# A change to a kernel

A Trainium2 kernel in raw Bass. Each change is traced through the code before it is run; then its result is given, and at the end why.

## The inputs

From the reference program:

~~~python
kernel_name = 'mk_sandwich_d1_jaxref_r8_e66c07'
~~~

The reference program's inputs, by name, type and shape:

~~~text
L0_attn_x: float32 [16, 256, 128]
L0_attn_ln_g: float32 [128]
L0_attn_ln_b: float32 [128]
L0_attn_W_h: float32 [128, 512]
L0_attn_b_h: float32 [512]
L0_attn_W_qk: float32 [128, 128]
L0_attn_b_qk: float32 [128]
L0_attn_os_gamma: float32 [4, 128]
L0_attn_os_beta: float32 [4, 128]
L0_attn_rel_emb: float32 [32, 1]
L0_attn_W_out: float32 [256, 128]
L0_attn_b_out: float32 [128]
L0_ffn_w1_w: float32 [512, 128]
L0_ffn_w1_s: float32 [512]
L0_ffn_w2_w: float32 [512, 128]
L0_ffn_w2_s: float32 [512]
L0_ffn_h1_w: float32 [512, 512]
L0_ffn_h1_s: float32 [512]
L0_ffn_h2_w: float32 [512, 512]
L0_ffn_h2_s: float32 [512]
L0_ffn_w3_w: float32 [128, 512]
L0_ffn_w3_s: float32 [128]
~~~

## The kernel

This version passes the check below. Parts that the changes do not touch are left out, as marked.

~~~python
from contextlib import ExitStack
import numpy as np
import concourse.bass as bass
from concourse import mybir
P = 128
DIM = 128
HID = 256
FFN = 512
TOKENS = 4096
ROW = 256
GROUP = 32
CHUNK = 512
CHUNKS = TOKENS // CHUNK
TILES = CHUNK // P
ROWS = CHUNK // ROW
KF = FFN // P
KH = HID // P
BUCKETS = 32
# ... lines 19 to 22 left out
W1, W2, H1, H2, W3 = 0, FFN, 2 * FFN, 2 * FFN + KF * FFN, 2 * FFN + 2 * KF * FFN
FFN_COLS = W3 + KF * DIM
FFN_PIECES = [(W1, H1), (H1, H2), (H2, FFN_COLS)]
WV, WG, WQK, WOUT = 0, HID, 2 * HID, 2 * HID + DIM
ATT_COLS = WOUT + KH * DIM
C_LNG, C_LNB, C_BG, C_BQK, C_GAMMA, C_BETA = 0, 1, 2, 4, 5, 9
C_S1, C_S2, C_SH1, C_SH2, C_S3 = 13, 17, 21, 25, 29
# ... lines 30 to 36 stand in the diff
ALU = mybir.AluOpType
ACT = mybir.ActivationFunctionType
AX_X = mybir.AxisListType.X
def build(nc, x, att_w, ffn_w, vectors, bias_v, b_out, rel_emb, one_hot, own_keys, identity, out):
    ctx = ExitStack()
    with ctx:
        def sb(name, shape, dt=F32):
            return ctx.enter_context(nc.sbuf_tensor(name, shape, dt))
        def sem(name):
            return ctx.enter_context(nc.semaphore(name))
        att = sb("att", [P, ATT_COLS])
        att_hi = sb("att_hi", [P, WOUT], F32R)
        att_lo = sb("att_lo", [P, WOUT], F32R)
        ffn = sb("ffn", [P, FFN_COLS])
        ffn_hi = sb("ffn_hi", [P, FFN_COLS], F32R)
        ffn_lo = sb("ffn_lo", [P, FFN_COLS], F32R)
        vec = sb("vec", [P, VEC_COLS])
        ident = sb("ident", [P, P])
        hot = sb("hot", [BUCKETS, GROUP * GROUP])
        own_key = sb("own_key", [P, GROUP])
        rel = sb("rel", [BUCKETS, 1])
        rel_wide = sb("rel_wide", [BUCKETS, P])
# ... lines 59 to 75 left out
        x_in = sb("x_in", [P, TILES, DIM])
        x_res = sb("x_res", [P, TILES, DIM])
        x_norm = sb("x_norm", [P, TILES, DIM])
        x_norm_b = sb("x_norm_b", [P, TILES, DIM])
        x_hat = sb("x_hat", [P, TILES, DIM])
# ... lines 81 to 93 left out
        x1 = sb("x1", [P, TILES, DIM])
        x1_hat = sb("x1_hat", [P, TILES, DIM])
        x1_res = sb("x1_res", [P, TILES, DIM])
        x1t_hi = sb("x1t_hi", [P, CHUNK], F32R)
        x1t_lo = sb("x1t_lo", [P, CHUNK], F32R)
# ... lines 99 to 102 left out
        h0_hi = sb("h0_hi", [P, KF, CHUNK], F32R)
        h0_lo = sb("h0_lo", [P, KF, CHUNK], F32R)
        gelu_t = sb("gelu_t", [P, KF, CHUNK])
        att_g = gelu_t[:, 0:2, :].rearrange("p m n -> p (m n)")[:, 0:WOUT]
        g1_hi = sb("g1_hi", [P, KF, CHUNK], F32R)
        g1_lo = sb("g1_lo", [P, KF, CHUNK], F32R)
        g2_hi, g2_lo = h0_hi, h0_lo
# ... lines 110 to 126 stand in the diff
            sem("consts_set"), sem("att_scaled"), sem("att_rounded"), sem("att_split"))
        lnb_set, bias_ps, bias_added, bias_split = sem("lnb_set"), sem("bias_ps"), sem("bias_added"), sem("bias_split")
        rel_wide_set, rel_ps, rel_set, gqk_set = sem("rel_wide_set"), sem("rel_ps"), sem("rel_set"), sem("gqk_set")
        ffn_rounded, ffn_split, lo_summed, lo_ps, lo_total_set, lo_flag_set = (
            sem("ffn_rounded"), sem("ffn_split"), sem("lo_summed"), sem("lo_ps"), sem("lo_total_set"),
            sem("lo_flag_set"))
        bn_done = {n: sem(f"bn_done_{n}") for n in bn}
        mv_done = {n: sem(f"mv_done_{n}") for n in bn}
        arg_done = {n: sem(f"arg_done_{n}") for n in bn}
        rstd_done = {n: sem(f"rstd_done_{n}") for n in bn}
        x_normed, x_hat_set, norm_b_set = sem("x_normed"), sem("x_hat_set"), sem("norm_b_set")
        xt_ps, xt_hi_set, xt_lo_set = sem("xt_ps"), sem("xt_hi_set"), sem("xt_lo_set")
        qk_ps, v_ps, gate_ps = sem("qk_ps"), sem("v_ps"), sem("gate_ps")
        qk_set, v_set, gate_set = sem("qk_set"), sem("v_set"), sem("gate_set")
        lin_k_head, quad_heads, lin_q_head = sem("lin_k_head"), sem("quad_heads"), sem("lin_q_head")
        lin_k_ps, lin_k_set, kv_ps, kv_set = sem("lin_k_ps"), sem("lin_k_set"), sem("kv_ps"), sem("kv_set")
        sim_ps, sim_biased, attn_set = sem("sim_ps"), sem("sim_biased"), sem("attn_set")
        mix_ps, gated_set = sem("mix_ps"), sem("gated_set")
        proj_ps, y_att_set, y_hat_set, x1_set, x1_hat_set = (
            sem("proj_ps"), sem("y_att_set"), sem("y_hat_set"), sem("x1_set"), sem("x1_hat_set"))
        x1_kept, x1t_ps, x1t_hi_set, x1t_lo_set = (
            sem("x1_kept"), sem("x1t_ps"), sem("x1t_hi_set"), sem("x1t_lo_set"))
        w1_ps, w2_ps, silu_set = sem("w1_ps"), sem("w2_ps"), sem("silu_set")
        h0_set, h0_hi_set, h0_lo_set = sem("h0_set"), sem("h0_hi_set"), sem("h0_lo_set")
        h1_ps, g1_hi_set, g1_lo_set = sem("h1_ps"), sem("g1_hi_set"), sem("g1_lo_set")
        h2_ps, g2_hi_set, g2_lo_set = sem("h2_ps"), sem("g2_hi_set"), sem("g2_lo_set")
        w3_ps, z_set, z_tok_ps, z_hat_set, out_ready = (
            sem("w3_ps"), sem("z_set"), sem("z_tok_ps"), sem("z_hat_set"), sem("out_ready"))
# ... lines 155 to 158 left out
        def cols(t):
            return slice(t * P, (t + 1) * P)
        def flat(buffer):
# ... lines 162 to 172 stand in the diff
            def load_residual(i):
                if follows_another(i):
                    sp.wait_ge(x1_set, i)
                sp.dma_start(x_res[:, :, :], x_chunks[i]).then_inc(res_loaded, 16)
            def store(f):
# ... lines 178 to 191 stand in the diff
                load_x(i + 2)
                store(i - 1)
            load_residual(CHUNKS - 2)
            store(CHUNKS - 3)
            load_residual(CHUNKS - 1)
            store(CHUNKS - 2)
            for f, (s, tiles, b) in HALVES:
                sp.wait_ge(out_ready, f + 1)
                sp.dma_start(out_chunks[CHUNKS - 1][:, tiles[0]:tiles[-1] + 1, :],
                             y_out[:, tiles[0]:tiles[-1] + 1, :]).then_inc(out_free, 16)
            sp.wait_ge(out_free, 16 * (CHUNKS + 2))
        @block.tensor
        def _(pe):
            def turn_x_hat(i):
                pe.wait_ge(x_hat_set, i + 1)
                for t in range(TILES):
                    last = pe.transpose(bank[B_TURN][:, cols(t)], x_hat[:, t, :], ident[:, :])
                last.then_inc(xt_ps, 1)
            def project_qk(i, after_projection=True):
                pe.wait_ge(xt_hi_set, i + 1)
                pe.wait_ge(xt_lo_set, i + 1)
                if after_projection and follows_another(i):
                    pe.wait_ge(y_att_set, i)
                ps = bank[B_TOK][:, :]
                w = slice(WQK, WQK + DIM)
                pe.matmul(ps, att_hi[:, w], xt_hi[:, :], start=True, stop=False)
                pe.matmul(ps, att_hi[:, w], xt_lo[:, :], start=False, stop=False)
                pe.matmul(ps, att_lo[:, w], xt_hi[:, :], start=False, stop=True).then_inc(qk_ps, 1)
            def project_v(i, tiles=range(TILES)):
                w = slice(WV, WV + HID)
                for t in tiles:
                    ps = bank[B_V[t // 2]][:, (t % 2) * HID:(t % 2 + 1) * HID]
                    pe.matmul(ps, xt_hi[:, cols(t)], att_hi[:, w], start=True, stop=False)
                    pe.matmul(ps, xt_lo[:, cols(t)], att_hi[:, w], start=False, stop=False)
                    pe.matmul(ps, xt_hi[:, cols(t)], att_lo[:, w], start=False, stop=False)
                    last = pe.matmul(ps, ones_r[:, :], bias_rows[:, :], start=False, stop=True)
                    if t % 2:
                        last.then_inc(v_ps, 1)
# ... lines 230 to 241 left out
            def similarities(i):
                pe.wait_ge(quad_heads, i + 1)
                pe.wait_ge(gate_set, KH * i + 1)
                for t in range(TILES):
                    last = pe.matmul(bank[B_SIM][:, cols(t)], head_t[:, QUAD_K, cols(t)],
                                     head_t[:, QUAD_Q, cols(t)], start=True, stop=True)
                last.then_inc(sim_ps, 1)
            def keys_values(i):
                pe.wait_ge(lin_k_set, i + 1)
# ... lines 251 to 257 left out
            def mix(i):
                pe.wait_ge(attn_set, i + 1)
                for k in range(KH):
# ... lines 261 to 263 left out
                    if k == 0:
                        pe.wait_ge(kv_set, i + 1)
                        pe.wait_ge(lin_q_head, i + 1)
                    for r in range(ROWS):
                        last = pe.matmul(bank[B_GATE[k]][:, r * ROW:(r + 1) * ROW],
                                         lin_kv[:, r, k * P:(k + 1) * P],
                                         head_t[:, LIN_Q, r * ROW:(r + 1) * ROW],
                                         start=False, stop=(r == ROWS - 1))
                    last.then_inc(mix_ps, 1)
            def project_out(i):
                pe.wait_ge(gated_set, KH * i + KH)
                for t in range(TILES):
                    for k in range(KH):
                        last = pe.matmul(bank[B_TOK][:, cols(t)], gated_t[:, k, cols(t)],
                                         att[:, WOUT + k * DIM:WOUT + (k + 1) * DIM],
                                         start=(k == 0), stop=(k == KH - 1))
# ... lines 280 to 287 stand in the diff
                pe.matmul(ps, ffn_hi[:, w], hi, start=start, stop=False)
# ... lines 289 to 297 stand in the diff
                        if m >= 2 and at == W2:
# ... lines 299 to 329 stand in the diff
                    pe.wait_ge(g2_hi_set, KF * f + k + 1)
                    pe.wait_ge(g2_lo_set, KF * f + k + 1)
                    last = weigh(bank[b0 + B_LAST][:, s], W3 + k * DIM, g2_hi[:, k, s], g2_lo[:, k, s],
                                 k == 0, k == KF - 1, with_lo)
                if KF - 1 in blocks:
                    last.then_inc(w3_ps, 1)
            def turn_z(f, tiles, to_bank):
                pe.wait_ge(z_set, f + 1)
                for t in tiles:
                    last = pe.transpose(bank[to_bank][:, cols(t)], z_t[:, cols(t)], ident[:, :])
                last.then_inc(z_tok_ps, 1)
# ... lines 341 to 352 stand in the diff
                      start=True, stop=True).then_inc(bias_ps, 1)
            for k in range(KH + 1):
                last = pe.matmul(bank[B_BIAS][:, HID + k:HID + k + 1], att[:, WG + k * P:WG + (k + 1) * P],
                                 col(C_LNB), start=True, stop=True)
# ... lines 357 to 386 stand in the diff
                    pe.wait_ge(x1t_hi_set, f + 1)
                    pe.wait_ge(x1t_lo_set, f + 1)
                    gated_layer(f, with_lo)
                    project_out(i)
                    first_hidden_layer(f, with_lo)
# ... lines 392 to 431 stand in the diff
            has_lo = pe.value_load(lo_flag[0:1, 0:1], min_val=0, max_val=1)
            with pe.If(has_lo):
                steps(True)
# ... lines 435 to 437 left out
        def _(act):
            def activations_qk(i):
                act.wait_ge(qk_ps, i + 1)
                act.activation(qk_t[:, :], bank[B_TOK][:, :], ACT.Silu,
                               bias=bias_gqk[:, KH:KH + 1]).then_inc(qk_set, 1)
# ... lines 443 to 447 left out
            def copy_keys(i):
                act.wait_ge(lin_k_ps, i + 1)
                act.copy(flat(lin_k), bank[B_TURN][:, :]).then_inc(lin_k_set, 1)
# ... lines 451 to 455 left out
            def round_x_hat(i):
                act.wait_ge(xt_ps, i + 1)
                act.copy(xt_hi[:, :], bank[B_TURN][:, :]).then_inc(xt_hi_set, 1)
            def scale_kv(i):
                act.wait_ge(kv_ps, i + 1)
                act.mul(flat(lin_kv), bank[B_KV][:, :], 1.0 / ROW).then_inc(kv_set, 1)
            def round_ffn(p):
                a, b = FFN_PIECES[p]
                act.wait_ge(ffn_in[p], 16)
                act.copy(ffn_hi[:, a:b], ffn[:, a:b]).then_inc(ffn_rounded, 1)
            def sum_ffn_low(p):
                a, b = FFN_PIECES[p]
                act.wait_ge(ffn_split, p + 1)
                act.activation(ffn[:, a:b], ffn_lo[:, a:b].bitcast(F32), ACT.Abs,
# ... lines 470 to 476 stand in the diff
                    act.wait_ge(w1_ps, KF * f + m + 1)
                    act.activation(silu_t[:, m, s], bank[b0 + 2 * m % 4][:, s], ACT.Silu,
                                   scale=col(C_S1 + m)).then_inc(silu_set, 1)
            def gelus(f, ps_done, scale, hi, hi_set, part=WHOLE):
                s, tiles, b0 = part
                for m in range(KF):
# ... lines 483 to 485 left out
                    act.activation(hi[:, m, s], bank[b0 + m][:, s], ACT.Gelu,
                                   scale=col(scale + m)).then_inc(hi_set, 1)
            def scale_z(f, part=WHOLE):
                s, tiles, b0 = part
                act.wait_ge(w3_ps, f + 1)
                act.mul(z_t[:, s], bank[b0 + B_LAST][:, s], col(C_S3)).then_inc(z_set, 1)
            act.dma_start(rel[:, :], rel_emb).then_inc(rel_in, 16)
            act.dma_start(hot[:, :], one_hot).then_inc(rel_in, 16)
            act.dma_start(own_key[:, :], own_keys).then_inc(rel_in, 16)
# ... lines 495 to 500 left out
            act.copy(att_hi[:, :], att_g).then_inc(att_rounded, 1)
            round_x_hat(0)
            act.wait_ge(gqk_set, 1)
# ... lines 504 to 514 stand in the diff
            sum_ffn_low(0)
            copy_keys(1)
# ... lines 517 to 524 stand in the diff
                if ahead:
                    round_x_hat(i + 1)
# ... lines 527 to 543 stand in the diff
                gelus(f, h1_ps, C_SH1, g1_hi, g1_hi_set, part)
            for f, part in HALVES:
                gelus(f, h2_ps, C_SH2, g2_hi, g2_hi_set, part)
            for f, part in HALVES:
                scale_z(f, part)
        @block.vector
        def _(dve):
            def statistics(name, i, tile_of, tiles=range(TILES)):
                for t in tiles:
                    last = dve.bn_stats(bn[name][:, t, :], tile_of(t))
                last.then_inc(bn_done[name], 1)
                dve.wait_ge(bn_done[name], i + 1)
                dve.sem_inc(waits_passed, 1)
                for t in tiles:
                    last = dve.bn_aggr(mv[name][:, t, :], bn[name][:, t, :])
                last.then_inc(mv_done[name], 1)
            def normalize(name, to, tile_of, done, root=0, tiles=range(TILES)):
                for t in tiles:
                    last = dve.tensor_scalar(to[:, t, :], tile_of(t), mv[name][:, t, 0:1],
                                             rstd[name][:, root + t:root + t + 1],
                                             ALU.subtract, ALU.mult)
                last.then_inc(done, 1)
            def of(buffer):
                return lambda t: buffer[:, t, :]
# ... lines 568 to 582 stand in the diff
                                  ALU.subtract).then_inc(xt_lo_set, 1)
            def heads(i):
                dve.wait_ge(qk_set, i + 1)
                for h, done in ((LIN_K, lin_k_head), (QUAD_K, None), (QUAD_Q, quad_heads)):
                    last = dve.tensor_scalar(head_t[:, h, :], qk_t[:, :], col(C_GAMMA + h),
                                             col(C_BETA + h), ALU.mult, ALU.add)
                    if done is not None:
                        last.then_inc(done, 1)
            def attention(i):
                dve.wait_ge(sim_ps, i + 1)
                dve.scalar_tensor_tensor(sim_b[:, :, :], bank[B_SIM][:, :].rearrange("p (t q) -> p t q", q=P),
                                         1.0 / GROUP, rel_bias[:, :].unsqueeze(1).broadcast_to([P, TILES, P]),
                                         ALU.mult, ALU.add).then_inc(sim_biased, 1)
                dve.wait_ge(sim_biased, i + 1)
                dve.scalar_tensor_tensor(flat(attn), flat(sim_b), 0.0, flat(sim_b),
                                         ALU.max, ALU.mult).then_inc(attn_set, 1)
            def gate_mix(i):
                for k in range(KH):
                    dve.wait_ge(mix_ps, KH * i + k + 1)
                    dve.tensor_tensor(gated_t[:, k, :], bank[B_GATE[k]][:, :], gate_t[:, k, :],
                                      ALU.mult).then_inc(gated_set, 1)
            def add_x_norm(i):
                dve.wait_ge(proj_ps, i + 1)
                dve.wait_ge(norm_b_set, i + 1)
                dve.tensor_tensor(flat(y_att), bank[B_TOK][:, :], flat(x_norm_b),
                                  ALU.add).then_inc(y_att_set, 1)
                dve.wait_ge(y_att_set, i + 1)
                statistics("att", i, of(y_att))
            def y_normalize(i):
                dve.wait_ge(rstd_done["att"], i + 1)
                normalize("att", y_hat, of(y_att), y_hat_set)
            def add_x(i):
                dve.wait_ge(y_hat_set, i + 1)
                dve.wait_ge(res_loaded, 16 * i + 16)
                if follows_another(i):
                    dve.wait_ge(x1_kept, i)
                dve.tensor_tensor(flat(x1), flat(y_hat), flat(x_res), ALU.add).then_inc(x1_set, 1)
            def x1_statistics(i):
                dve.wait_ge(x1_set, i + 1)
                statistics("x1", i, of(x1))
            def x1_normalize(i):
                dve.wait_ge(rstd_done["x1"], i + 1)
# ... lines 625 to 631 stand in the diff
                def product(m):
                    dve.wait_ge(silu_set, KF * f + m + 1)
                    dve.wait_ge(w2_ps, KF * f + m + 1)
                    dve.scalar_tensor_tensor(h0[:, m, s], bank[b0 + 2 * m % 4 + 1][:, s], col(C_S2 + m),
                                             silu_t[:, m, s], ALU.mult, ALU.mult).then_inc(h0_set, 1)
                def low(m):
                    dve.wait_ge(h0_hi_set, KF * f + m + 1)
                    dve.tensor_tensor(h0_lo[:, m, s], h0[:, m, s], h0_hi[:, m, s].bitcast(F32),
                                      ALU.subtract).then_inc(h0_lo_set, 1)
                product(0)
                for m in range(1, KF):
                    product(m)
                    low(m - 1)
                low(KF - 1)
            def low_gelu(f, m, hi, lo, hi_set, lo_set, part=WHOLE):
                s, tiles, b0 = part
                dve.wait_ge(hi_set, KF * f + m + 1)
                dve.tensor_tensor(lo[:, m, s], gelu_t[:, m, s], hi[:, m, s].bitcast(F32),
                                  ALU.subtract).then_inc(lo_set, 1)
            def z_statistics(f, b=B_TOK, tiles=range(TILES)):
                dve.wait_ge(z_tok_ps, f + 1)
                statistics("ffn", f, of_bank(b), tiles)
            def z_normalize(f, b=B_TOK, tiles=range(TILES)):
                dve.wait_ge(rstd_done["ffn"], f + 1)
                normalize("ffn", z_hat, of_bank(b), z_hat_set, tiles=tiles)
# ... lines 657 to 663 left out
            x_statistics(0)
# ... lines 665 to 668 left out
            last.then_inc(lnb_set, 1)
            dve.wait_ge(rel_in, 48)
            dve.tensor_scalar(rel_wide[:, :], rel[:, 0:1].broadcast_to([BUCKETS, P]), 1.0, None,
# ... lines 672 to 677 stand in the diff
                              ALU.subtract).then_inc(att_split, 1)
            dve.wait_ge(bias_ps, 2)
            dve.wait_ge(bias_in, 32)
# ... lines 681 to 694 stand in the diff
                last = dve.tensor_tensor(rel_picked[:, n * half:(n + 1) * half, :],
                                         bank[B_REL[n]][:, :].rearrange("p (q k) -> p q k", k=GROUP),
                                         own_key[:, :].unsqueeze(1).broadcast_to([P, half, GROUP]), ALU.mult)
# ... lines 698 to 700 left out
            dve.wait_ge(rel_set, 2)
            for g in range(P // GROUP):
# ... lines 703 to 730 stand in the diff
            dve.wait_ge(lo_total_set, 1)
            dve.tensor_scalar(lo_flag[:, :], lo_total[:, :], 0.0, None, ALU.is_gt).then_inc(lo_flag_set, 1)
            def low_gelu1(f, m):
                low_gelu(f, m, g1_hi, g1_lo, g1_hi_set, g1_lo_set)
            def low_gelu2(f, m):
                low_gelu(f, m, g2_hi, g2_lo, g2_hi_set, g2_lo_set)
            def step(i, ahead):
                f = i - 1
                if ahead:
# ... lines 740 to 752 left out
                if ahead:
                    low_x_hat(i + 1)
                    x_normalize(i + 1)
                low_gelu2(f, 0)
                low_gelu2(f, 1)
                x1_normalize(i)
                low_gelu2(f, 2)
# ... lines 760 to 775 stand in the diff
                    for m in range(KF):
                        low_gelu(f, m, hi, lo, hi_set, lo_set, part)
            for f, (s, tiles, b0) in HALVES:
                z_statistics(f, b0 + B_Z, tiles)
            for f, (s, tiles, b0) in HALVES:
                z_normalize(f, b0 + B_Z, tiles)
        @block.gpsimd
        def _(pool):
# ... lines 784 to 786 left out
            def root(name, i, twice=False, tiles=range(TILES)):
                after(mv_done[name], i + 1)
                a, b = tiles[0], tiles[-1] + 1
                last = pool.tensor_scalar(arg[name][:, a:b], mv[name][:, a:b, 1], 1.0, EPS,
                                          ALU.mult, ALU.add)
                if twice:
                    last = pool.tensor_scalar(arg[name][:, TILES:2 * TILES], mv[name][:, :, 1], 1.0 + EPS,
                                              EPS * EPS, ALU.mult, ALU.add)
                    b = 2 * TILES
                last.then_inc(arg_done[name], 1)
# ... lines 797 to 802 stand in the diff
                    pool.wait_ge(y_att_set, i)
                pool.tensor_tensor(x_norm_b[:, :, :], x_norm[:, :, :],
                                   bout[:, :].unsqueeze(1).broadcast_to([P, TILES, DIM]),
                                   ALU.add).then_inc(norm_b_set, 1)
            def lin_q(i):
                after(qk_set, i + 1)
                pool.tensor_scalar(head_t[:, LIN_Q, :], qk_t[:, :], col(C_GAMMA + LIN_Q),
                                   col(C_BETA + LIN_Q), ALU.mult, ALU.add).then_inc(lin_q_head, 1)
            def round_h0(f, part=WHOLE):
                s, tiles, b0 = part
                for m in range(KF):
                    after(h0_set, KF * f + m + 1)
                    pool.tensor_scalar(h0_hi[:, m, s], h0[:, m, s], 1.0, 0.0,
                                       ALU.mult, ALU.add).then_inc(h0_hi_set, 1)
            def keep_x1(f):
                if follows_another(f):
                    pool.wait_ge(out_ready, f)
                after(x1_set, f + 1)
                pool.tensor_scalar(flat(x1_res), flat(x1), 1.0, 0.0, ALU.mult, ALU.add).then_inc(x1_kept, 1)
            def make_out(f):
                pool.wait_ge(z_hat_set, f + 1)
# ... lines 824 to 844 stand in the diff
                if ahead:
                    add_b_out(i + 1)
                    lin_q(i + 1)
                root("ffn", i - 1)
                make_out(i - 1)
                keep_x1(i)
            with pool.Fori(1, CHUNKS - 1) as i:
                step(i, True)
            step(CHUNKS - 1, False)
            for f, part in HALVES:
                round_h0(f, part)
            for f, (s, tiles, b0) in HALVES:
                root("ffn", f, tiles=tiles)
            for f, (s, tiles, b0) in HALVES:
                pool.wait_ge(z_hat_set, f + 1)
                pool.wait_ge(out_free, 16 * CHUNKS)
# ... lines 861 to 873 left out
def _one_hot():
    hot = _bucket_table()[None, :, :] == np.arange(BUCKETS)[:, None, None]
# ... lines 876 to 912 left out
~~~

## The check

Each version is built for the chip and then run in the instruction-level simulator with its race detector on. The run must end, and the outputs must be finite and agree with the reference within bounds. A version can fail by a data race, a semaphore race, a deadlock, NaN or inf, wrong values, a read of memory that it has not written, or a refusal by the build. The simulator fills memory that was never written with NaN and refuses most reads of bytes that still belong to an earlier tile. The race detector takes semaphore waits and drains, with what follows from them, as order. Queue order serves between TensorE's matmuls and transposes, except in the row-tile case below; on another engine it does not order a compute instruction's write after an earlier compute instruction's read, whatever the distance. It also counts as data races, when nothing orders them, two engines on one PSUM bank and 32-partition quadrant, reads included; two matmuls from different row tiles of one tiling mode into one bank and quadrant; and two Pool instructions in which different Q7 cores both read or both write the same 16 partitions, the cores being counted from each operand's start partition. A wait on an engine's compute instruction covers its earlier compute instructions. Most reads of SBUF or PSUM bytes last written under another tensor's name are refused, padding included.

## Change 1, to the kernel above

~~~diff
--- before.py
+++ after.py
@@ -30,7 +30,8 @@
 VEC_COLS = 30
 QUAD_Q, LIN_Q, QUAD_K, LIN_K = range(4)
 WHOLE = (slice(0, CHUNK), range(TILES), 0)
-HALVES = [(CHUNKS - 1 + h, (slice(h * ROW, (h + 1) * ROW), range(2 * h, 2 * h + 2), 4 * h)) for h in range(2)]
+HALVES = [(CHUNKS - 1 + h, (slice(h * ROW, (h + 1) * ROW), range(2 * h, 2 * h + 2), 4 - 4 * h))
+          for h in range(2)]
 F32 = mybir.dt.float32
 F32R = mybir.dt.float32r
 I32 = mybir.dt.int32
@@ -110,17 +111,19 @@
         z_t = sb("z_t", [P, CHUNK])
         z_hat = sb("z_hat", [P, TILES, DIM])
         y_out = sb("y_out", [P, TILES, DIM])
-        bn = {n: sb(f"bn_{n}", [P, TILES, 6]) for n in ("x", "att", "x1", "ffn")}
-        mv = {n: sb(f"mv_{n}", [P, TILES, 2]) for n in ("x", "att", "x1", "ffn")}
-        arg = {n: sb(f"arg_{n}", [P, 2 * TILES]) for n in ("x", "att", "x1", "ffn")}
-        rstd = {n: sb(f"rstd_{n}", [P, 2 * TILES]) for n in ("x", "att", "x1", "ffn")}
+        NORMS = ("x0", "x", "att", "x1", "ffn")
+        bn = {n: sb(f"bn_{n}", [P, TILES, 6]) for n in NORMS}
+        mv = {n: sb(f"mv_{n}", [P, TILES, 2]) for n in NORMS}
+        arg = {n: sb(f"arg_{n}", [P, 2 * TILES]) for n in NORMS}
+        rstd = {n: sb(f"rstd_{n}", [P, 2 * TILES]) for n in NORMS}
         bank = [ctx.enter_context(nc.psum_tensor(f"bank{b}", [P, CHUNK], F32)) for b in range(8)]
         B_LAST, B_V, B_TURN1, B_KV, B_GATE, B_SIM, B_TURN, B_TOK = 0, (1, 2), 3, 5, (4, 5), 4, 6, 7
         B_REL, B_BIAS = (3, 0), 2
-        B_Z = 1
+        B_LAST_Z, B_Z = 3, 1
         vec_in, att_in, x_loaded, res_loaded = sem("vec_in"), sem("att_in"), sem("x_loaded"), sem("res_loaded")
         rel_in, ident_in, bout_in, bias_in = sem("rel_in"), sem("ident_in"), sem("bout_in"), sem("bias_in")
         ffn_in = [sem(f"ffn_in{p}") for p in range(len(FFN_PIECES))]
+        out_w_in = sem("out_w_in")
         out_free = sem("out_free")
         waits_passed = sem("waits_passed")
         consts_set, att_scaled, att_rounded, att_split = (
@@ -162,11 +165,15 @@
             return buffer[:, :, :].rearrange("p t d -> p (t d)")
         def follows_another(i):
             return not (isinstance(i, int) and i == 0)
+        def x_norm_of(i):
+            return ("x", i - 1, x_in) if follows_another(i) else ("x0", 0, x_res)
+        def turn1_bank(i):
+            return B_TURN if isinstance(i, int) and i == CHUNKS - 1 else B_TURN1
         block = ctx.enter_context(nc.Block())
         @block.sync
         def _(sp):
             def load_x(i):
-                if follows_another(i):
+                if follows_another(i) and not (isinstance(i, int) and i == 1):
                     sp.wait_ge(x_hat_set, i)
                     sp.wait_ge(x_normed, i)
                 sp.dma_start(x_in[:, :, :], x_chunks[i]).then_inc(x_loaded, 16)
@@ -178,14 +185,16 @@
                 sp.wait_ge(out_ready, f + 1)
                 sp.dma_start(out_chunks[f], y_out[:, :, :]).then_inc(out_free, 16)
             sp.sem_inc(out_free, 16)
-            load_x(0)
+            load_residual(0)
             sp.dma_start(vec[:, :], vectors).then_inc(vec_in, 16)
-            sp.dma_start(att[:, :], att_w).then_inc(att_in, 16)
+            sp.dma_start(att[:, 0:WOUT], att_w[:, 0:WOUT]).then_inc(att_in, 16)
             sp.dma_start(ident[:, :], identity).then_inc(ident_in, 16)
-            load_residual(0)
-            for p, (a, b) in enumerate(FFN_PIECES):
+            load_x(1)
+            a, b = FFN_PIECES[0]
+            sp.dma_start(ffn[:, a:b], ffn_w[:, a:b]).then_inc(ffn_in[0], 16)
+            sp.dma_start(att[:, WOUT:ATT_COLS], att_w[:, WOUT:ATT_COLS]).then_inc(out_w_in, 16)
+            for p, (a, b) in list(enumerate(FFN_PIECES))[1:]:
                 sp.dma_start(ffn[:, a:b], ffn_w[:, a:b]).then_inc(ffn_in[p], 16)
-            load_x(1)
             load_x(2)
             with sp.Fori(1, CHUNKS - 2) as i:
                 load_residual(i)
@@ -280,8 +289,10 @@
                 last.then_inc(proj_ps, 1)
             def turn_x1_hat(i):
                 pe.wait_ge(x1_hat_set, i + 1)
+                if isinstance(i, int) and i == CHUNKS - 1:
+                    pe.wait_ge(lin_k_set, CHUNKS)
                 for t in range(TILES):
-                    last = pe.transpose(bank[B_TURN1][:, cols(t)], x1_hat[:, t, :], ident[:, :])
+                    last = pe.transpose(bank[turn1_bank(i)][:, cols(t)], x1_hat[:, t, :], ident[:, :])
                 last.then_inc(x1t_ps, 1)
             def weigh(ps, at, hi, lo, start, stop, with_lo):
                 w = slice(at, at + P)
@@ -289,9 +300,9 @@
                 if with_lo:
                     pe.matmul(ps, ffn_lo[:, w], hi, start=False, stop=False)
                 return pe.matmul(ps, ffn_hi[:, w], lo, start=False, stop=stop)
-            def gated_layer(f, with_lo, part=WHOLE):
+            def gated_layer(f, with_lo, part=WHOLE, blocks=range(KF)):
                 s, tiles, b0 = part
-                for m in range(KF):
+                for m in blocks:
                     for at, b, done in ((W1, 2 * m % 4, w1_ps), (W2, 2 * m % 4 + 1, w2_ps)):
                         if m >= 2 and at == W1:
                             pe.wait_ge(silu_set, KF * f + m - 1)
@@ -299,31 +310,33 @@
                             pe.wait_ge(h0_set, KF * f + m - 1)
                         weigh(bank[b0 + b][:, s], at + m * P, x1t_hi[:, s], x1t_lo[:, s], True, True,
                               with_lo).then_inc(done, 1)
-            def hidden_layer(f, at, hi, lo, hi_set, lo_set, done, with_lo, part):
+            def hidden_layer(f, at, hi, lo, hi_set, lo_set, done, blocks, with_lo, part):
                 s, tiles, b0 = part
                 def product(m, k):
                     return weigh(bank[b0 + m][:, s], at + k * FFN + m * P, hi[:, k, s], lo[:, k, s],
                                  k == 0, k == KF - 1, with_lo)
+                early = [m for m in blocks if m < KF - 1]
                 for k in range(KF - 1):
                     pe.wait_ge(hi_set, KF * f + k + 1)
                     pe.wait_ge(lo_set, KF * f + k + 1)
-                    product(0, k)
-                for k in range(KF - 1):
-                    product(1, k)
+                    product(early[0], k)
+                for m in early[1:]:
+                    for k in range(KF - 1):
+                        product(m, k)
                 pe.wait_ge(hi_set, KF * f + KF)
                 pe.wait_ge(lo_set, KF * f + KF)
-                product(0, KF - 1).then_inc(done, 1)
-                product(1, KF - 1).then_inc(done, 1)
-                for m in range(2, KF):
+                for m in early:
+                    product(m, KF - 1).then_inc(done, 1)
+                if KF - 1 in blocks:
                     for k in range(KF):
-                        last = product(m, k)
+                        last = product(KF - 1, k)
                     last.then_inc(done, 1)
-            def first_hidden_layer(f, with_lo, part=WHOLE):
-                pe.wait_ge(silu_set, KF * f + KF - 1)
+            def first_hidden_layer(f, with_lo, part=WHOLE, blocks=range(KF)):
+                pe.wait_ge(silu_set, KF * f + KF)
                 pe.wait_ge(h0_set, KF * f + KF - 1)
-                hidden_layer(f, H1, h0_hi, h0_lo, h0_hi_set, h0_lo_set, h1_ps, with_lo, part)
+                hidden_layer(f, H1, h0_hi, h0_lo, h0_hi_set, h0_lo_set, h1_ps, blocks, with_lo, part)
             def second_hidden_layer(f, with_lo, part=WHOLE):
-                hidden_layer(f, H2, g1_hi, g1_lo, g1_hi_set, g1_lo_set, h2_ps, with_lo, part)
+                hidden_layer(f, H2, g1_hi, g1_lo, g1_hi_set, g1_lo_set, h2_ps, range(KF), with_lo, part)
             def last_layer(f, blocks, with_lo, part=WHOLE):
                 s, tiles, b0 = part
                 for k in blocks:
@@ -341,12 +354,6 @@
             pe.wait_ge(consts_set, 1)
             for n in range(WARM_UP):
                 pe.matmul(bank[0][:, :], h0_hi[:, 0, 0:P], h0_hi[:, 0, :], start=True, stop=True)
-            pe.wait_ge(rel_in, 48)
-            pe.wait_ge(rel_wide_set, 1)
-            for n in range(2):
-                last = pe.matmul(bank[B_REL[n]][:, :], rel_wide[:, :], hot[:, n * CHUNK:(n + 1) * CHUNK],
-                                 start=True, stop=True)
-            last.then_inc(rel_ps, 1)
             pe.wait_ge(att_in, 16)
             pe.wait_ge(lnb_set, 1)
             pe.matmul(bank[B_BIAS][0:BR, 0:HID], lnb_pair[:, :], att[:, WV:WV + HID],
@@ -357,30 +364,39 @@
             last.then_inc(bias_ps, 1)
             pe.wait_ge(ident_in, 16)
             turn_x_hat(0)
+            pe.wait_ge(rel_in, 48)
+            pe.wait_ge(rel_wide_set, 1)
+            for n in range(2):
+                last = pe.matmul(bank[B_REL[n]][:, :], rel_wide[:, :], hot[:, n * CHUNK:(n + 1) * CHUNK],
+                                 start=True, stop=True)
+            last.then_inc(rel_ps, 1)
             pe.wait_ge(att_split, 1)
             project_qk(0)
             project_gate(0)
             pe.wait_ge(bias_split, 1)
             pe.wait_ge(gqk_set, 1)
             project_v(0)
+            turn_x_hat(1)
+            similarities(0)
+            pe.wait_ge(xt_lo_set, 2)
             turn_keys(0)
-            similarities(0)
+            pe.wait_ge(qk_set, 1)
+            project_qk(1, after_projection=False)
             keys_values(0)
-            turn_x_hat(1)
-            project_qk(1, after_projection=False)
             mix(0)
-            project_v(1)
+            pe.wait_ge(out_w_in, 16)
             pe.wait_ge(qk_set, 2)
             project_out(0)
+            project_v(1)
             turn_keys(1)
             project_gate(1)
             similarities(1)
             keys_values(1)
             mix(1)
+            turn_x1_hat(0)
             pe.wait_ge(lo_summed, len(FFN_PIECES))
             pe.matmul(bank[0][0:1, 0:len(FFN_PIECES)], ones[:, :], lo_sums[:, :],
                       start=True, stop=True).then_inc(lo_ps, 1)
-            turn_x1_hat(0)
             def steps(with_lo):
                 def ffn_and_attention(i, ahead):
                     f = i - 1
@@ -392,40 +408,44 @@
                     if ahead:
                         turn_x_hat(i + 1)
                     second_hidden_layer(f, with_lo)
+                    if ahead:
+                        project_qk(i + 1)
                     last_layer(f, range(KF - 1), with_lo)
                     if ahead:
-                        project_qk(i + 1)
                         project_v(i + 1, range(TILES // 2))
+                    else:
+                        turn_x1_hat(i)
                     last_layer(f, [KF - 1], with_lo)
                     if ahead:
                         project_v(i + 1, range(TILES // 2, TILES))
                         pe.wait_ge(qk_set, i + 2)
-                    else:
-                        pe.wait_ge(y_att_set, i + 1)
-                    turn_z(f, range(TILES), B_TOK)
-                    if ahead:
+                        turn_z(f, range(TILES), B_TOK)
                         turn_keys(i + 1)
                         project_gate(i + 1)
-                    turn_x1_hat(i)
-                    if ahead:
                         similarities(i + 1)
                         keys_values(i + 1)
+                        turn_x1_hat(i)
                         mix(i + 1)
                 with pe.Fori(1, CHUNKS - 1) as i:
                     ffn_and_attention(i, True)
                 ffn_and_attention(CHUNKS - 1, False)
+                (fa, a), (fb, b) = HALVES
                 pe.wait_ge(x1t_hi_set, CHUNKS)
                 pe.wait_ge(x1t_lo_set, CHUNKS)
-                for f, part in HALVES:
-                    if f == CHUNKS:
-                        pe.wait_ge(z_hat_set, CHUNKS - 1)
-                    gated_layer(f, with_lo, part)
-                for f, part in HALVES:
-                    first_hidden_layer(f, with_lo, part)
-                for f, part in HALVES:
-                    second_hidden_layer(f, with_lo, part)
-                for f, part in HALVES:
-                    last_layer(f, range(KF), with_lo, part)
+                pe.wait_ge(y_att_set, CHUNKS)
+                gated_layer(fa, with_lo, a, range(KF // 2))
+                turn_z(CHUNKS - 2, range(TILES), B_LAST_Z)
+                gated_layer(fa, with_lo, a, range(KF // 2, KF))
+                pe.wait_ge(z_hat_set, CHUNKS - 1)
+                gated_layer(fb, with_lo, b, range(KF // 2))
+                first_hidden_layer(fa, with_lo, a, range(KF // 2))
+                gated_layer(fb, with_lo, b, range(KF // 2, KF))
+                first_hidden_layer(fa, with_lo, a, range(KF // 2, KF))
+                first_hidden_layer(fb, with_lo, b)
+                second_hidden_layer(fa, with_lo, a)
+                second_hidden_layer(fb, with_lo, b)
+                last_layer(fa, range(KF), with_lo, a)
+                last_layer(fb, range(KF), with_lo, b)
                 for f, (s, tiles, b0) in HALVES:
                     turn_z(f, tiles, b0 + B_Z)
             pe.wait_ge(lo_flag_set, 1)
@@ -470,7 +490,7 @@
                                accum_out=lo_sums[:, p:p + 1]).then_inc(lo_summed, 1)
             def round_x1_hat(i):
                 act.wait_ge(x1t_ps, i + 1)
-                act.copy(x1t_hi[:, :], bank[B_TURN1][:, :]).then_inc(x1t_hi_set, 1)
+                act.copy(x1t_hi[:, :], bank[turn1_bank(i)][:, :]).then_inc(x1t_hi_set, 1)
             def silu_w1(f, part=WHOLE):
                 s, tiles, b0 = part
                 for m in range(KF):
@@ -504,11 +524,13 @@
             activations_qk(0)
             activations_gate(0)
             activations_v(0)
+            round_x_hat(1)
             copy_keys(0)
             round_ffn(0)
-            round_x_hat(1)
+            act.wait_ge(lin_q_head, 1)
+            act.wait_ge(quad_heads, 1)
+            activations_qk(1)
             scale_kv(0)
-            activations_qk(1)
             round_ffn(1)
             round_ffn(2)
             activations_v(1)
@@ -517,8 +539,8 @@
             activations_gate(1)
             sum_ffn_low(1)
             scale_kv(1)
+            round_x1_hat(0)
             sum_ffn_low(2)
-            round_x1_hat(0)
             def step(i, ahead):
                 silu_w1(i - 1)
                 gelus(i - 1, h1_ps, C_SH1, g1_hi, g1_hi_set)
@@ -527,17 +549,16 @@
                 gelus(i - 1, h2_ps, C_SH2, g2_hi, g2_hi_set)
                 if ahead:
                     activations_qk(i + 1)
-                scale_z(i - 1)
-                if ahead:
+                    scale_z(i - 1)
                     activations_v(i + 1)
                     copy_keys(i + 1)
                     activations_gate(i + 1)
+                    scale_kv(i + 1)
                 round_x1_hat(i)
-                if ahead:
-                    scale_kv(i + 1)
             with act.Fori(1, CHUNKS - 1) as i:
                 step(i, True)
             step(CHUNKS - 1, False)
+            scale_z(CHUNKS - 2)
             for f, part in HALVES:
                 silu_w1(f, part)
             for f, part in HALVES:
@@ -568,15 +589,21 @@
             def of_bank(b):
                 return lambda t: bank[b][:, cols(t)]
             def x_statistics(i):
-                dve.wait_ge(x_loaded, 16 * i + 16)
-                statistics("x", i, of(x_in))
+                name, n, source = x_norm_of(i)
+                if follows_another(i):
+                    dve.wait_ge(x_loaded, 16 * i)
+                else:
+                    dve.wait_ge(res_loaded, 16)
+                statistics(name, n, of(source))
             def x_normalize_twice(i):
-                dve.wait_ge(rstd_done["x"], i + 1)
-                normalize("x", x_hat, of(x_in), x_hat_set, root=TILES)
+                name, n, source = x_norm_of(i)
+                dve.wait_ge(rstd_done[name], n + 1)
+                normalize(name, x_hat, of(source), x_hat_set, root=TILES)
             def x_normalize(i):
+                name, n, source = x_norm_of(i)
                 if follows_another(i):
                     dve.wait_ge(norm_b_set, i)
-                normalize("x", x_norm, of(x_in), x_normed)
+                normalize(name, x_norm, of(source), x_normed)
             def low_x_hat(i):
                 dve.wait_ge(xt_hi_set, i + 1)
                 dve.tensor_tensor(xt_lo[:, :], bank[B_TURN][:, :], xt_hi[:, :].bitcast(F32),
@@ -625,7 +652,7 @@
                 normalize("x1", x1_hat, of(x1), x1_hat_set)
             def low_x1_hat(i):
                 dve.wait_ge(x1t_hi_set, i + 1)
-                dve.tensor_tensor(x1t_lo[:, :], bank[B_TURN1][:, :], x1t_hi[:, :].bitcast(F32),
+                dve.tensor_tensor(x1t_lo[:, :], bank[turn1_bank(i)][:, :], x1t_hi[:, :].bitcast(F32),
                                   ALU.subtract).then_inc(x1t_lo_set, 1)
             def gated_layer(f, part=WHOLE):
                 s, tiles, b0 = part
@@ -672,6 +699,7 @@
                               ALU.mult).then_inc(rel_wide_set, 1)
             dve.wait_ge(att_in, 16)
             dve.tensor_scalar(att_g, att[:, 0:WOUT], col(C_LNG), None, ALU.mult).then_inc(att_scaled, 1)
+            x_statistics(1)
             x_normalize_twice(0)
             dve.wait_ge(att_rounded, 1)
             dve.tensor_tensor(att_lo[:, :], att_g, att_hi[:, :].bitcast(F32),
@@ -681,14 +709,15 @@
             dve.tensor_tensor(bias_gqk[:, :], bank[B_BIAS][:, HID:HID + KH + 1], col(C_BG, KH + 1), ALU.add).then_inc(gqk_set, 1)
             dve.tensor_tensor(bias_sum[:, :], bank[B_BIAS][0:BR, 0:HID], bias_raw[:, :], ALU.add).then_inc(bias_added, 1)
             low_x_hat(0)
-            x_normalize(0)
             dve.wait_ge(bias_added, 1)
             dve.tensor_copy(bias_rnd[:, :], bias_sum[:, :])
             dve.tensor_copy(bias_rows[:, :], bias_sum[:, :]).then_inc(bias_added, 1)
             dve.wait_ge(bias_added, 2)
             dve.tensor_tensor(bias_rows[GROUP:BR, :], bias_sum[GROUP:BR, :],
                               bias_rnd[GROUP:BR, :].bitcast(F32), ALU.subtract).then_inc(bias_split, 1)
+            x_normalize_twice(1)
             heads(0)
+            x_normalize(0)
             dve.wait_ge(rel_ps, 1)
             half = GROUP // 2
             for n in range(2):
@@ -703,28 +732,18 @@
                 s = slice(g * GROUP, (g + 1) * GROUP)
                 last = dve.tensor_scalar(rel_bias[s, s], rel_group[s, :], float(DIM) ** 0.5, None, ALU.mult)
             last.then_inc(rel_set, 1)
-            x_statistics(1)
-            x_normalize_twice(1)
+            low_x_hat(1)
             dve.wait_ge(rel_set, 3)
             attention(0)
-            low_x_hat(1)
-            def low_ffn(p):
-                a, b = FFN_PIECES[p]
-                dve.wait_ge(ffn_rounded, p + 1)
-                dve.tensor_tensor(ffn_lo[:, a:b], ffn[:, a:b], ffn_hi[:, a:b].bitcast(F32),
-                                  ALU.subtract).then_inc(ffn_split, 1)
-            low_ffn(0)
-            gate_mix(0)
             heads(1)
             x_normalize(1)
-            low_ffn(1)
+            gate_mix(0)
             add_x_norm(0)
             y_normalize(0)
             add_x(0)
             x1_statistics(0)
             attention(1)
             x1_normalize(0)
-            low_ffn(2)
             low_x1_hat(0)
             dve.wait_ge(lo_ps, 1)
             dve.reduce_sum(lo_total[:, :], bank[0][0:1, 0:len(FFN_PIECES)], AX_X).then_inc(lo_total_set, 1)
@@ -760,16 +779,19 @@
                 low_gelu2(f, 3)
                 if ahead:
                     heads(i + 1)
-                z_statistics(f)
+                    z_statistics(f)
+                    attention(i + 1)
                 low_x1_hat(i)
                 if ahead:
-                    attention(i + 1)
-                z_normalize(f)
+                    z_normalize(f)
             with dve.Fori(1, CHUNKS - 1) as i:
                 step(i, True)
             step(CHUNKS - 1, False)
-            for f, part in HALVES:
-                gated_layer(f, part)
+            (fa, a), (fb, b) = HALVES
+            z_statistics(CHUNKS - 2, B_LAST_Z)
+            gated_layer(fa, a)
+            z_normalize(CHUNKS - 2, B_LAST_Z)
+            gated_layer(fb, b)
             for hi, lo, hi_set, lo_set in ((g1_hi, g1_lo, g1_hi_set, g1_lo_set),
                                            (g2_hi, g2_lo, g2_hi_set, g2_lo_set)):
                 for f, part in HALVES:
@@ -797,6 +819,9 @@
                 pool.wait_ge(arg_done[name], i + 1)
                 pool.tensor_tensor(rstd[name][:, a:b], arg[name][:, a:b], minus_half[:, a:b],
                                    ALU.pow).then_inc(rstd_done[name], 1)
+            def root_x(i):
+                name, n, source = x_norm_of(i)
+                root(name, n, twice=True)
             def add_b_out(i):
                 pool.wait_ge(x_normed, i + 1)
                 if follows_another(i):
@@ -824,21 +849,29 @@
                 pool.wait_ge(out_free, 16 * f + 16)
                 pool.tensor_tensor(flat(y_out), flat(z_hat), flat(x1_res), ALU.add).then_inc(out_ready, 1)
             pool.wait_ge(consts_set, 1)
-            root("x", 0, twice=True)
+            root_x(0)
             pool.wait_ge(vec_in, 16)
             pool.wait_ge(bout_in, 16)
+            root_x(1)
+            lin_q(0)
             add_b_out(0)
-            lin_q(0)
-            root("x", 1, twice=True)
+            def low_ffn(p):
+                a, b = FFN_PIECES[p]
+                pool.wait_ge(ffn_rounded, p + 1)
+                pool.tensor_tensor(ffn_lo[:, a:b], ffn[:, a:b], ffn_hi[:, a:b].bitcast(F32),
+                                   ALU.subtract).then_inc(ffn_split, 1)
+            low_ffn(0)
+            low_ffn(1)
             pool.wait_ge(mix_ps, KH)
             lin_q(1)
             root("att", 0)
             add_b_out(1)
             root("x1", 0)
             keep_x1(0)
+            low_ffn(2)
             def step(i, ahead):
                 if ahead:
-                    root("x", i + 1, twice=True)
+                    root_x(i + 1)
                 round_h0(i - 1)
                 root("att", i)
                 root("x1", i)
~~~

### Trace

1. Hunks in order.
 - Constants: `HALVES` takes `b0 = 4 - 4 * h`. Half 7 gets banks 4-7, half 8 gets banks 0-3.
 - Buffers: a fifth statistics name "x0", `B_LAST_Z = 3`, semaphore `out_w_in`.
 - Helpers: `x_norm_of`, `turn1_bank` (bank 6 for integer i = 7, else 3).
 - SP: chunk 0 goes to `x_res`, `load_x(1)` needs no wait, and `att` arrives in two DMAs.
 - PE: `turn_x1_hat` gains a bank and a wait; `gated_layer` and `hidden_layer` take `blocks`; prologue, loop and tail are reordered.
 - ACT: prologue reordered; `scale_z` leaves the last step.
 - DVE: `x_statistics` uses the helper; `low_ffn` leaves; `z_statistics`, `attention` and `z_normalize` move; the tail gets `z_normalize(CHUNKS - 2, B_LAST_Z)`.
 - Pool: `root_x`, `low_ffn`, prologue order. Its `step` changes only in the first root call.

2. Input for chunk 0. Does each read follow its load? `x_statistics(0)` waits `res_loaded` 16 and reads `x_res`. For i = 1 it waits `x_loaded` 16, which the first `x_in` load gives; for i = 2 it waits 32. The indices of "x" become i - 1, so `rstd_done["x"]` >= n + 1 = i matches. `load_residual(1)` waits `x1_set` 1, which `add_x(0)` raises after both normalisations of chunk 0 on DVE. Ordered.

3. Split `att`. Scaling and bias matmuls use columns below `WOUT`, guarded by `att_in`. Only `project_out` reads `WOUT` onwards, and PE waits `out_w_in` 16 before `project_out(0)`. Closed.

4. Prologue, PSUM. `turn_x_hat(1)` overwrites bank 6 after `project_qk(0)` waited `xt_lo_set` 1, the last read of it. `turn_keys(0)` overwrites bank 6 after `pe.wait_ge(xt_lo_set, 2)`. `project_qk(1)` writes bank 7 after `qk_set` 1. `project_out(0)` writes it after `qk_set` 2.

5. Prologue, ACT. `activations_qk(1)` overwrites `qk_t`. Its readers are `heads(0)` on DVE and `lin_q(0)` on Pool; `act.wait_ge(lin_q_head, 1)` and `act.wait_ge(quad_heads, 1)` stand before it. Pool issues `lin_q(0)` before any `low_ffn`, so the first wait can be met.

6. `low_ffn` on Pool: all operands are SBUF, legal for that engine. `low_ffn(1)` needs `round_ffn(1)`, which follows `scale_kv(0)`; `keys_values(0)` does not depend on that Pool call in any printed line. `low_ffn(2)` follows `keep_x1(0)`, while ACT reaches `sum_ffn_low(2)` after `round_x1_hat(0)`, and PE turns x1 before it waits `lo_summed`. No printed cycle here.

7. Middle trip, i = 3, f = 2. `project_qk(4)` waits `xt_hi_set` 5, `xt_lo_set` 5, `y_att_set` 4. DVE places `low_x_hat(4)` before `low_gelu2(2, 0)`, so nothing waits on a later PE item. After `keys_values(4)`, PE turns x1 of 3 into bank 3; ACT has `scale_kv(4)` then `round_x1_hat(3)`, DVE has `attention(4)` then `low_x1_hat(3)`. These orders agree. `z_normalize(2)` reads bank 7; `project_out(4)` overwrites it after `gated_set`, raised by DVE `gate_mix(4)` in a later step, which covers the earlier read.

8. Last step, i = 7. `turn_x1_hat(7)` writes bank 6 after `lin_k_set` 8, so ACT's key copy is over. `x1_hat_set` 8 comes from `x1_normalize(7)`, before `low_gelu2(6, 2)`, which PE has already consumed in `last_layer(f, range(KF - 1))`. The tail then waits `x1t_hi_set` 8, `x1t_lo_set` 8 and `y_att_set` 8 before banks 4-7 are used. `turn_z(6)` into bank 3 waits `z_set` 7, which covers ACT's earlier `gelus` on banks 0-3.

9. DVE tail. In the loop `z_normalize` runs for f = 0 to 5, so `z_hat_set` stands at 6. Step 7 skips both z calls, since they sit under `if ahead`. Then DVE runs `z_statistics(CHUNKS - 2, B_LAST_Z)`, `gated_layer(fa, a)`, `z_normalize(CHUNKS - 2, B_LAST_Z)`. Question: can `gated_layer(7)` finish before that `z_normalize`?

10. Inside it, `product(0)`, `product(1)`, then `low(0)`: `dve.wait_ge(h0_hi_set, KF * f + m + 1)` with f = 7, m = 0 asks for 29. The incrementer is Pool's `round_h0`, four per chunk. Through chunk 6 it has given 28, the last four in Pool `step(7, False)` as `round_h0(6)`. The 29th comes from `round_h0(7, a)`, placed after that step in `for f, part in HALVES: round_h0(f, part)`.

11. What stands before it on Pool? `step(7, False)` runs `round_h0(6)`, `root("att", 7)`, `root("x1", 7)`, `root("ffn", 6)`, `make_out(6)`, `keep_x1(7)`. `root("ffn", 6)` is satisfied by DVE's `z_statistics(6)`. `make_out(6)` begins `pool.wait_ge(z_hat_set, f + 1)`, that is 7. From step 9 the value is 6, and only `z_normalize(6)` raises it.

12. The circle: DVE stands at `h0_hi_set` >= 29 and has not issued `z_normalize(6)`; Pool stands at `z_hat_set` >= 7 and has not issued `round_h0(7)`. The Trainium skill's architecture page says each engine has its own instruction stream, synchronised only by semaphores, so a wait in one stream holds what follows it there. Before the change, `z_normalize(f)` ran in DVE's step 7, ahead of `gated_layer(7)`, which let `make_out(6)` through. The Pool tail is printed and did not move. PE also stops, at `z_hat_set` 7 or earlier at `h0_set` 30, and cannot supply either count.

13. Remaining place: `first_hidden_layer(fa)` in two parts over `hidden_layer`. Blocks [0, 1] then [2, 3] raise `h1_ps` in order of m, as ACT's `gelus` expects. Nothing found.

14. Weighing. No race emerged from the printed lines, and the prologue and loop orders hold. The wait cycle between DVE and Pool at the tail does not depend on timing; both values of `has_lo` lead to it, since DVE and Pool do not branch there. The forecast is that the run stops for ever with the final chunk unfinished.

Verdict before the run: it deadlocks (chance of passing: 3 in 100).

### Result

The version deadlocked.

~~~text
DeadlockException: Deadlock detected!
simulate(): machine quiescent with 34 timeline(s) still parked — deadlock:
  core 0 I-102: parked on SemWait { wait: SyncWait { sync_type: semaphore, id: 201, ant_name: Some("out_ready"), wait_mode: sem_ge_imm, wait_value: Some(7), wait_reg: None }, receive_overhead_ns: 0 }
  core 0 I-1512: parked on SemWait { wait: SyncWait { sync_type: semaphore, id: 200, ant_name: Some("z_hat_set"), wait_mode: sem_ge_imm, wait_value: Some(7), wait_reg: None }, receive_overhead_ns: 29 }
  core 0 I-1932: parked on SemWait { wait: SyncWait { sync_type: semaphore, id: 185, ant_name: Some("w1_ps"), wait_mode: sem_ge_imm, wait_value: Some(33), wait_reg: None }, receive_overhead_ns: 8 }
[cut]
~~~

## Trying a fix

Steps 9 to 12 found this circle: I-1512, `z_hat_set` 7, is PE's wait before `gated_layer(fb)`; I-102, `out_ready` 7, is SP's `store(6)` behind Pool's `make_out(6)`; I-1932, `w1_ps` 33, is ACT's `silu_w1(8)`, starved by PE. `z_normalize(6)` must precede DVE's first wait on `round_h0(7)`. The rest is cut.

~~~diff
--- before.py
+++ after.py
@@ -790,6 +790,6 @@
             (fa, a), (fb, b) = HALVES
             z_statistics(CHUNKS - 2, B_LAST_Z)
+            z_normalize(CHUNKS - 2, B_LAST_Z)
             gated_layer(fa, a)
-            z_normalize(CHUNKS - 2, B_LAST_Z)
             gated_layer(fb, b)
             for hi, lo, hi_set, lo_set in ((g1_hi, g1_lo, g1_hi_set, g1_lo_set),
~~~

`z_normalize(6)` needs only `rstd_done["ffn"]` 7, which Pool's `root("ffn", 6)` gives before `make_out(6)`. PE issues `turn_z(6)` after two blocks that wait for no product, so DVE can reach it. Pool then passes to `round_h0(7)`. The same rstd wait covers `make_out(5)` reading `z_hat`, and bank 3 stays guarded by `z_hat_set` 7. The remaining risk is a fault in the tail that never ran, above all the split `first_hidden_layer`; its printed waits agree. Chance of passing: 88 in 100.

The patched version passed the check.

The patched version passed in the simulator, not on a chip. The patch cures the fault. It gives up the overlap of DVE's `gated_layer(7)` with Pool's root. "`z_normalize(6)` must precede" is too strong: Pool could instead issue `round_h0(7)` before `make_out(6)`, an order no run tested alone. The message names no engine, and Pool also waits for `z_hat_set` 7, in `make_out(6)`. The split `first_hidden_layer` now ran clean.

## Why change 1 failed

The rule comes from the code's waits and the Trainium skill's architecture page, where engines run their own streams and meet only at semaphores: a call that another engine awaits may not stand behind a wait that only that engine's later work can meet. Before the change `z_normalize(f)` ran in DVE's `step` on every trip, step 7 included, ahead of the tail's `gated_layer`. A chip would hang too.

The trace in hindsight. The forecast was right. Steps 9 to 12 decided it, with the counts 6, 7, 28 and 29.

One clause of step 12 is false in its second half: PE stops "at `z_hat_set` 7 or earlier at `h0_set` 30". DVE issues `product(0)` and `product(1)` before `low(0)`, so `h0_set` reaches 30, PE finishes `gated_layer(fa)` and stands at `z_hat_set` 7.

Step 7's order for `gate_mix(4)` and the `copy_keys` and bank claims of steps 4 and 8 lean partly on left-out lines. The patched version passed with the prologue, the loop and PE's tail as the change wrote them, so no second fault showed there on the paths that ran, and step 13's reading of the split layer holds.

To carry over. When a call that raises a semaphore moves behind other work on its engine, list what that work waits for and check that no supplying engine first waits, directly or through another engine, on the moved call.
